# A change to a kernel

A Trainium2 kernel in raw Bass. Each change is traced through the code before it is run; then its result is given, and at the end why.

## The kernel

This version passes the check below. Parts that the changes do not touch are left out, as marked.

~~~python
from contextlib import ExitStack
import concourse.bass as bass
from concourse import mybir
ALU = mybir.AluOpType
ACT = mybir.ActivationFunctionType
AX = mybir.AxisListType
F32 = mybir.dt.float32
F32R = mybir.dt.float32r
U32 = mybir.dt.uint32
I32 = mybir.dt.int32
P = 128
BANK = 512
LN_EPS = 1e-5
def kernel_body(nc, x, ctx_t, wq, bq_t, wk, bk_t, wv, bv_t, wo, bo, router_w, router_b,
                                w1, b1_t, w2, b2, out):
    B, NQ, D = x.shape
    DC, NK = ctx_t.shape[1:]
    T = B * NQ
    TT = T // P
    KD = D // P
    KC = DC // P
    HEADS, HD = 16, D // 16
# ... lines 23 to 26 left out
    E, _, HID = w1.shape
# ... lines 28 to 30 left out
    CHUNKS = len(CHUNK_TILES)
    TILE0 = [sum(CHUNK_TILES[:c]) for c in range(CHUNKS)]
    KEY0 = [P * t for t in TILE0]
    KEYS = [min(NK, KEY0[c] + P * CHUNK_TILES[c]) - KEY0[c] for c in range(CHUNKS)]
# ... lines 35 to 38 left out
    HALF = P // 2
# ... lines 40 to 46 left out
    PROJ_BANKS = 3
    assert HALF_UNITS % PROJ_BANKS == 0
    HG = HID // (4 * P)
    HT = HID // P
    TOP_K = 2
    BLOCK = 2 * P
    BT = BLOCK // P
    assert T <= 2 * BLOCK
# ... lines 55 to 60 stand in the diff
    with ExitStack() as stack:
        def sb(name, shape, dt, where=stack):
            return where.enter_context(nc.sbuf_tensor(name, shape, dt))
        def sem(name):
            return stack.enter_context(nc.semaphore(name))
        ps = stack.enter_context(nc.psum_tensor("ps", [P, 8, BANK], F32))
        SCORE_BANK, PROJ_BANK, PV_BANK = 0, 4, 7
        ident = sb("ident", [P, P], F32)
        ones = sb("ones", [P, P], F32)
# ... lines 70 to 93 left out
        def place(name, shape, dt, where):
            n = 4
            for m in shape[1:]:
                n *= m
            used[0] += n
            return sb(name, shape, dt, where)
# ... lines 100 to 132 left out
        moe, used[0] = ExitStack(), 0
        w_raw = [None, place("w_raw1", [P, 2, 4, BANK], F32, moe)]
        w_hi = [place("w_hi0", [P, 2, 4, BANK], F32R, moe)]
# ... lines 136 to 145 left out
        w_hi.append(place("w_hi1", [P, 2, 4, BANK], F32R, moe))
        w_lo.append(place("w_lo1", [P, 2, 4, BANK], F32R, moe))
# ... lines 148 to 155 stand in the diff
        pad_to(LOW, "moe_pad", moe)
        acc = place("acc", [P, TT, D], F32, moe)
# ... lines 158 to 160 left out
        wo_raw = place("wo_raw", [P, KD, D], F32, stage2)
        wo_hi = place("wo_hi", [P, KD, D], F32R, stage2)
# ... lines 163 to 172 stand in the diff
        b1_sb = place("b1_sb", [P, E, HT], F32, moe)
        rb_bc = place("rb_bc", [P, E], F32, moe)
        assert used[0] <= LOW + 4 * (6 * KC * KEYS_PAD + 4 * KC * D)
        b2_sb = place("b2_sb", [E, D], F32, moe)
# ... lines 177 to 183 stand in the diff
        top = sb("top", [P, TT, 8], F32, moe)
        top_at = sb("top_at", [P, TT, 8], U32, moe)
# ... lines 186 to 189 left out
        keep = sb("keep", [P, TT, E], F32, moe)
# ... lines 191 to 194 left out
        gates = sb("gates", [P, TT, E], F32, moe)
# ... lines 196 to 205 stand in the diff
        sums = [sb(f"sums{i}", [P, PAD + E], F32, moe) for i in range(4)]
        past = sb("past", [P, TABLE, E], F32, moe)
        past_n = sb("past_n", [P, TABLE, E], F32, moe)
# ... lines 209 to 211 left out
        base = sb("base", [P, TABLE], F32, moe)
        table_f = sb("table_f", [P, TABLE + 1], F32, moe)
        table = sb("table", [P, TABLE + 1], I32, moe)
# ... lines 215 to 220 left out
        x_loaded, wq_loaded, bias_loaded, wkv_loaded = sem("x_loaded"), sem("wq_loaded"), sem("bias_loaded"), sem("wkv_loaded")
        ctx_loaded = [sem(f"ctx_loaded{i}") for i in range(2)]
        q_loaded, wo_loaded = sem("q_loaded"), sem("wo_loaded")
# ... lines 224 to 230 stand in the diff
        q_ready, q_done = sem("q_ready"), sem("q_done")
        var_ready, sd_ready, xn_ready = sem("var_ready"), sem("sd_ready"), sem("xn_ready")
        xt_ready, xt_high, xt_split = sem("xt_ready"), sem("xt_high"), sem("xt_split")
        vector_step = sem("vector_step")
        qbd_high, qbd_ready = sem("qbd_high"), sem("qbd_ready")
        ctx_high, ctx_split = sem("ctx_high"), sem("ctx_split")
        proj_ready, proj_high, proj_split = sem("proj_ready"), sem("proj_high"), sem("proj_split")
        scores_ready, part_max, negmax_ready = sem("scores_ready"), sem("part_max"), sem("negmax_ready")
        exp_done, total_ready, rinv_ready, diag_ready = sem("exp_done"), sem("total_ready"), sem("rinv_ready"), sem("diag_ready")
        pv_added, pv_pieces, rows_taken = sem("pv_added"), sem("pv_pieces"), sem("rows_taken")
        pt_ready, pt_high, pt_split = sem("pt_ready"), sem("pt_high"), sem("pt_split")
        pv_ready, pv_taken = sem("pv_ready"), sem("pv_taken")
        wo_high, wo_split, ot_high, ot_split = sem("wo_high"), sem("wo_split"), sem("ot_high"), sem("ot_split")
        x1_product = sem("x1_product")
        rw_high, rw_split, numbers_ready = sem("rw_high"), sem("rw_split"), sem("numbers_ready")
        logits_product, negtop_ready, eg_ready = sem("logits_product"), sem("negtop_ready"), sem("eg_ready")
# ... lines 247 to 260 stand in the diff
        KEY_UNITS = [0, 1]
# ... lines 262 to 273 left out
        def units_of(s):
            half, c = (1 - s // CHUNKS) if s >= 0 else 0, s % CHUNKS
# ... lines 276 to 285 left out
        def h_cols(c):
            return slice(c % 2 * BLOCK, (c % 2 + 1) * BLOCK)
# ... lines 288 to 294 stand in the diff
            return slice(PIECE * piece, PIECE * (piece + 1))
        def three_pass(pe, acc_ap, a_hi, a_lo, b_hi, b_lo, start, stop):
            pe.matmul(acc_ap, a_hi, b_hi, start=start, stop=False)
            pe.matmul(acc_ap, a_hi, b_lo, start=False, stop=False)
            return pe.matmul(acc_ap, a_lo, b_hi, start=False, stop=stop)
        block = stack.enter_context(nc.Block())
        @block.sync
        def _(sp):
# ... lines 303 to 356 left out
            def load_w1(e, g, slot):
# ... lines 358 to 360 left out
                sp.dma_start(w_raw[slot][:, 0], src).then_inc(w1_loaded[slot], 16)
            def load_w2(e, g, slot):
                src = w2_view[e, g] if isinstance(e, int) else \
                    w2_view[bass.ds(e, 1), g].rearrange("o p j d -> (o p) j d")
                sp.dma_start(w_raw[slot][:, 1], src).then_inc(w2_loaded[slot], 16)
            load_w1(0, 0, 0)
            load_w2(0, 0, 0)
# ... lines 368 to 373 stand in the diff
                expert = sp.value_load(table[0:1, bass.ds(b, 1)], min_val=0, max_val=E - 1)
                expert_next = sp.value_load(table[0:1, bass.ds(b + 1, 1)], min_val=0, max_val=E - 1)
                for g in range(HG):
                    owner_next = expert if g + 2 < HG else expert_next
                    sp.wait_ge(w1_split, pieces_done(b, g, PIECES - 1))
# ... lines 379 to 390 stand in the diff
            nc.gpsimd.memset(qbd_hi[:].bitcast(F32), 0.0).then_inc(zeroed, 1)
            nc.gpsimd.memset(qbd_lo[:].bitcast(F32), 0.0).then_inc(zeroed, 1)
            nc.gpsimd.memset(no_query[:], 0.0).then_inc(zeroed, 1)
            nc.gpsimd.memset(ones[:], 1.0).then_inc(zeroed, 1)
            nc.gpsimd.memset(ctx_raw[(CHUNKS - 1) % 2][:, :, KEYS[-1]:KEYS_EVEN[-1]], 0.0).then_inc(zeroed, 1)
            pool.wait_ge(zeroed, 6)
            nc.gpsimd.affine_select(out=ident[:], in_=ident[:], compare_op=ALU.not_equal, fill=1.0, base=0,
                                    pattern=[[-1, P]], channel_multiplier=1).then_inc(ident_ready, 1)
# ... lines 399 to 409 left out
            def place_queries(b, g):
                for half in range(2):
                    for quad in range(HPG):
                        rows, cols = slice(HD * quad, HD * (quad + 1)), slice(NQ * (quad % 2), NQ * (quad % 2 + 1))
# ... lines 414 to 447 left out
            nc.gpsimd.iota(expert_no[:], pattern=[[1, E]], base=0, channel_multiplier=0,
                           allow_small_or_imprecise_dtypes=True).then_inc(numbers_ready, 1)
            nc.gpsimd.tensor_copy(rw_hi[:], rw_raw[:]).then_inc(rw_high, 1)
            pool.wait_ge(rw_high, 1)
            nc.gpsimd.tensor_tensor(rw_lo[:], rw_raw[:], rw_hi[:].bitcast(F32), ALU.subtract).then_inc(rw_split, 1)
            nc.gpsimd.iota(slot_no[:], pattern=[[1, BLOCK]], base=0, channel_multiplier=0,
                           allow_small_or_imprecise_dtypes=True).then_inc(numbers_ready, 1)
            nc.gpsimd.iota(block_no[:], pattern=[[1, TABLE]], base=0, channel_multiplier=0,
# ... lines 456 to 463 stand in the diff
                nc.scalar.activation(warmed[:, i:i + 1], ones[:, 0:1], fn)
# ... lines 465 to 467 left out
            nc.scalar.copy(wq_hi[:], wq_raw[:]).then_inc(wq_high, 1)
# ... lines 469 to 474 left out
            def proj_high_part(unit, n, bank):
                kind, a, c = unit
                act.wait_ge(proj_ready, n + 1)
                if kind == "keys":
                    m = KEYS_EVEN[c]
                    for i in range(2):
                        rows = slice(i * HALF, (i + 1) * HALF)
# ... lines 482 to 488 left out
            def job_high(b, s, ks):
                for k in ks:
                    n = UNIT0[s % CHUNKS] + k
                    bank = PROJ_BANK + (n % PROJ_BANKS)
# ... lines 493 to 509 left out
            def take_rows(b, s):
                act.wait_ge(pv_pieces, STEPS * b + s + 1)
                nc.scalar.copy(rinv_rows[:], ps[:, PV_BANK, 2 * P:3 * P]).then_inc(rows_taken, 1)
# ... lines 513 to 516 left out
            def step(b, s, before, last=False):
                act.wait_ge(negmax_ready, STEPS * b + s + 1)
                w = KEY0[FULL]
                nc.scalar.activation(probs[:, 0:w].rearrange("p (c k) -> p c k", c=FULL),
                                     ps[:, SCORE_BANK:SCORE_BANK + FULL, 0:KEYS[0]], ACT.Exp,
                                     bias=negmax[:, 0:1], accum_out=rowsum[:, 0:1]).then_inc(exp_done, 1)
                nc.scalar.activation(probs[:, w:NK], ps[:, SCORE_BANK + FULL, 0:KEYS[FULL]], ACT.Exp,
                                     bias=negmax[:, 0:1], accum_out=rowsum[:, 1:2]).then_inc(exp_done, 1)
                has_job = not (last and s >= CHUNKS)
                if before is not None:
                    take_rows(*before)
                if has_job:
                    job_high(b, s, range(EARLY))
                for c in range(CHUNKS):
                    act.wait_ge(pt_ready, CHUNKS * (STEPS * b + s) + c + 1)
                    n = CHUNK_TILES[c]
                    nc.scalar.copy(pt_mix[:, TILE0[c]:TILE0[c] + n, 0, :],
                                   ps[:, SCORE_BANK + c, 0:n * P].rearrange("p (t r) -> p t r", t=n)
                                   ).then_inc(pt_high, 1)
                if has_job:
                    job_high(b, s, range(EARLY, UNITS[s % CHUNKS]))
                if last and s == CHUNKS:
                    act.wait_ge(pv_taken, STEPS * (B - 1) + 1)
                    context_high(slice(0, TILES_BEFORE * P))
                if last and s == CHUNKS + 1:
                    act.wait_ge(wo_loaded, 16)
                    nc.scalar.copy(wo_hi[:], wo_raw[:]).then_inc(wo_high, 1)
# ... lines 544 to 573 left out
            warm(ACT.Exp, 3)
# ... lines 575 to 581 stand in the diff
            last.then_inc(eg_ready, 1)
            for piece in range(PIECES):
                w1_high_piece(1, piece)
# ... lines 585 to 596 stand in the diff
                act.wait_ge(b1_set, b + 1)
                is_wide = act.value_load(wide[0:1, bass.ds(b, 1)], min_val=0, max_val=1)
                with act.If(is_wide > 0):
                    for c in range(HT):
                        act.wait_ge(h_ready, HT * b + c + 1)
# ... lines 602 to 604 left out
                        last.then_inc(h_high, 1)
# ... lines 606 to 610 left out
                        elif c % 4 == 2:
# ... lines 612 to 632 stand in the diff
                                cols = slice(i * P, (i + 1) * P)
                                last = nc.scalar.activation(h[:, cols], ps[:, turned_bank(i), cols], ACT.Relu,
                                                            bias=b1_cur[:, 0, 4 * g + i:4 * g + i + 1])
# ... lines 636 to 644 stand in the diff
            def step(ins):
                steps[0] += 1
                ins.then_inc(vector_step, 1)
                dve.wait_ge(vector_step, steps[0])
# ... lines 649 to 831 left out
            nc.vector.tensor_scalar(negtop[:], top[:, :, 0], -1.0, None, ALU.mult).then_inc(negtop_ready, 1)
# ... lines 833 to 838 left out
            step(last)
# ... lines 840 to 846 stand in the diff
            step(nc.vector.reciprocal(ginv[:], gsum[:]))
            for t in range(TT):
                last = nc.vector.tensor_scalar(gates[:, t, :], egk[:, t, :], ginv[:, t:t + 1], None, ALU.mult)
# ... lines 850 to 881 stand in the diff
                                                op0=ALU.is_gt, op1=ALU.add))
# ... lines 883 to 905 left out
            nc.vector.tensor_scalar(wide[:], left2[:], float(P), None, ALU.is_gt).then_inc(wide_ready, 1)
            gathered_low(0)
            for piece in range(PIECES):
# ... lines 909 to 930 stand in the diff
                        cols = h_cols(c)
                        dve.wait_ge(h_high, HT * b + c + 1)
                        nc.vector.tensor_tensor(h_lo[:, cols], h_f32[:, cols], h_hi[:, cols].bitcast(F32),
                                                ALU.subtract).then_inc(h_split, 1)
# ... lines 935 to 939 left out
                        elif c % 4 == 3:
# ... lines 941 to 966 stand in the diff
                                cols = slice(i * P, (i + 1) * P)
                                last = nc.vector.tensor_scalar(h[:, cols], ps[:, turned_bank(i), cols],
                                                               b1_cur[:, 0, 4 * g + i:4 * g + i + 1], 0.0, ALU.add, ALU.max)
                        last.then_inc(h_relu, 1)
                        dve.wait_ge(h_high, HT * b + 4 * g + 4)
                        dve.wait_ge(h_relu, HG * b + g + 1)
                        nc.vector.tensor_tensor(h_lo[:], h_f32[:], h_hi[:].bitcast(F32), ALU.subtract).then_inc(h_split, 4)
                        for piece in range(PIECES):
# ... lines 975 to 990 stand in the diff
                pe.wait_ge(xn_ready, n)
# ... lines 992 to 1005 left out
            def project(unit, n, bank):
                kind, a, c = unit
# ... lines 1008 to 1052 left out
            def step(b, s, before, last_batch=False):
                g, n = s // 2, STEPS * b + s
                if s % 2 == 0:
                    pe.wait_ge(qbd_ready, GROUPS * b + g + 1)
                    pe.wait_ge(proj_split, key_units_done(b, g))
                for c in range(CHUNKS):
                    if before is not None:
                        pe.wait_ge(pt_split, CHUNKS * (n - 1) + c + 1)
                    m = KEYS_EVEN[c]
                    cols = slice(KEY0[c], KEY0[c] + m)
                    pe.matmul(ps[:, SCORE_BANK + c, 0:m], qbd_hi[:, s, :], k_mix[:, s, cols], start=True, stop=False)
                    pe.matmul(ps[:, SCORE_BANK + c, 0:m], qbd_lo[:, s, :], k_mix[:, s, cols], start=False,
                              stop=True).then_inc(scores_ready, 1)
                if before is not None:
                    context(*before)
                has_job = not (last_batch and s >= CHUNKS)
                if has_job:
                    run_job(b, s, range(EARLY))
                if last_batch and s >= STEPS - 2:
                    output_projection(s - (STEPS - 2))
                for c in range(CHUNKS):
                    if c == 0 or c == FULL:
                        pe.wait_ge(exp_done, 2 * n + (1 if c == 0 else 2))
                    for i in range(CHUNK_TILES[c]):
                        r = rows_of(TILE0[c] + i)
                        key = KEY0[c] + i * P
                        last = pe.transpose(ps[0:r, SCORE_BANK + c, i * P:(i + 1) * P], probs[:, key:key + r], ident[:])
                    last.then_inc(pt_ready, 1)
                if has_job:
                    run_job(b, s, range(EARLY, UNITS[s % CHUNKS]))
                if last_batch and s == STEPS - 1:
                    output_projection(2)
# ... lines 1085 to 1100 left out
            last.then_inc(logits_product, 1)
            pe.wait_ge(logits_t_ready, 1)
# ... lines 1103 to 1124 stand in the diff
                    pe.wait_ge(h_split, HT * b + c - 1)
                cols = slice(i * P, (i + 1) * P)
                for k in range(KD):
# ... lines 1128 to 1134 stand in the diff
            def outputs(b, c, tiles):
                g, i = c // 4, c % 4
# ... lines 1137 to 1143 stand in the diff
                    last = three_pass(pe, ps[:, t, :], h_hi[:, rows], h_lo[:, rows],
# ... lines 1145 to 1224 stand in the diff
                    wide_block(b)
# ... lines 1226 to 1259 left out
~~~

## The check

Each version is built for the chip and then run in the instruction-level simulator with its race detector on. The run must end, and the outputs must be finite and agree with the reference within bounds. A version can fail by a data race, a semaphore race, a deadlock, NaN or inf, wrong values, a read of memory that it has not written, or a refusal by the build. The simulator fills memory that was never written with NaN and refuses most reads of bytes that still belong to an earlier tile. The race detector takes semaphore waits and drains, with what follows from them, as order. Queue order serves between TensorE's matmuls and transposes, except in the row-tile case below; on another engine it does not order a compute instruction's write after an earlier compute instruction's read, whatever the distance. It also counts as data races, when nothing orders them, two engines on one PSUM bank and 32-partition quadrant, reads included; two matmuls from different row tiles of one tiling mode into one bank and quadrant; and two Pool instructions in which different Q7 cores both read or both write the same 16 partitions, the cores being counted from each operand's start partition. A wait on an engine's compute instruction covers its earlier compute instructions. Most reads of SBUF or PSUM bytes last written under another tensor's name are refused, padding included.

## Change 1, to the kernel above

~~~diff
--- before.py
+++ after.py
@@ -55,6 +55,8 @@
     MAX_BLOCKS = (TOP_K * T + (E - 1) * (BLOCK - 1)) // BLOCK + 1
     TABLE = MAX_BLOCKS + 1
     q_dram = nc.dram_tensor("q_scratch", (D, T), F32, kind="Internal").ap()
+    xn_dram = nc.dram_tensor("xn_scratch", (T, D), F32, kind="Internal").ap()
+    out_flat = out.rearrange("b q d -> (b q) d")
     x_rows = x.rearrange("b q d -> (b q) d").rearrange("(t p) d -> p t d", p=P)
     out_rows = out.rearrange("b q d -> (b q) d").rearrange("(t p) d -> p t d", p=P)
     ctx_view = ctx_t.rearrange("b (c p) n -> b p c n", p=P)
@@ -148,8 +150,8 @@
         xn = place("xn", [P, TT, D], F32, moe)
         xt_hi = place("xt_hi", [P, KD, T], F32R, moe)
         xt_lo = place("xt_lo", [P, KD, T], F32R, moe)
-        sel = place("sel", [P, TT, BLOCK], F32R, moe)
-        sel_t = place("sel_t", [P, BT, T], F32R, moe)
+        sel = place("sel", [P, TT, BLOCK], F32, moe)
+        xg_raw = place("xg_raw", [P, BT, D], F32, moe)
         xg_hi = place("xg_hi", [P, KD, BLOCK], F32R, moe)
         xg_lo = place("xg_lo", [P, KD, BLOCK], F32R, moe)
         h_pre = place("h_pre", [P, BANK], F32, moe)
@@ -163,10 +165,8 @@
         wo_lo = place("wo_lo", [P, KD, D], F32R, stage2)
         stage2.close()
         used[0] = at
-        xn_hi = place("xn_hi", [P, TT, D], F32R, moe)
-        xn_lo = place("xn_lo", [P, TT, D], F32R, moe)
-        y_hi = place("y_hi", [P, BT, D], F32R, moe)
-        y_lo = place("y_lo", [P, BT, D], F32R, moe)
+        y_gated = place("y_gated", [P, BT, D], F32, moe)
+        place("stage2_rest", [P, 3 * KD - BT, D], F32, moe)
         rw_raw = place("rw_raw", [P, KD, E], F32, moe)
         rw_hi = place("rw_hi", [P, KD, E], F32R, moe)
         rw_lo = place("rw_lo", [P, KD, E], F32R, moe)
@@ -177,7 +177,13 @@
         before = place("before", [P, P], F32, moe)
         slot_no = place("slot_no", [P, BLOCK], F32, moe)
         b1_cur = sb("b1_cur", [P, 1, HT], F32, moe)
-        gate_cur = sb("gate_cur", [P, 1, TT], F32, moe)
+        who = sb("who", [P, TT, 2], F32, moe)
+        from_end = sb("from_end", [P, TT], F32, moe)
+        others = sb("others", [P, TT, E], F32, moe)
+        idx_next = sb("idx_next", [P, BT], U32, moe)
+        idx_cur = sb("idx_cur", [P, BT], U32, moe)
+        gate_next = sb("gate_next", [P, BT], F32, moe)
+        gate_cur = sb("gate_cur", [P, BT], F32, moe)
         key_cur = sb("key_cur", [P, 1, TT], F32, moe)
         logits_t = sb("logits_t", [E, T], F32, moe)
         logits = sb("logits", [P, TT, E], F32, moe)
@@ -196,10 +202,7 @@
         gates_e = sb("gates_e", [P, E, TT], F32, moe)
         gates_t = sb("gates_t", [E, T], F32, moe)
         block_no = sb("block_no", [P, TABLE], F32, moe)
-        seen = sb("seen", [P, TT + 1, E], F32, moe)
-        in_tile = sb("in_tile", [P, TT, E], F32, moe)
-        rank1 = sb("rank1", [P, TT, E], F32, moe)
-        rankk = sb("rankk", [P, TT, E], F32, moe)
+        count_sb = sb("count_sb", [P, E], F32, moe)
         rank_e = sb("rank_e", [P, E, TT], F32, moe)
         some = sb("some", [P, E], F32, moe)
         PAD = E // 2
@@ -224,7 +227,6 @@
         x1_loaded, bo_loaded, small_loaded = sem("x1_loaded"), sem("bo_loaded"), sem("small_loaded")
         w1_loaded = [sem(f"w1_loaded{i}") for i in range(2)]
         w2_loaded = [sem(f"w2_loaded{i}") for i in range(2)]
-        out_stored = sem("out_stored")
         q_stored = sem("q_stored")
         zeroed, ident_ready, psum_zeroed = sem("zeroed"), sem("ident_ready"), sem("psum_zeroed")
         wq_high, wq_split, wkv_high, wkv_split = sem("wq_high"), sem("wq_split"), sem("wkv_high"), sem("wkv_split")
@@ -247,14 +249,15 @@
         logits_t_ready, logits_turned, counts_taken = sem("logits_t_ready"), sem("logits_turned"), sem("counts_taken")
         gates_ready, gates_turned, gates_t_ready = sem("gates_ready"), sem("gates_turned"), sem("gates_t_ready")
         b2_product = sem("b2_product")
-        counts_product, table_ready, xn_high, xn_split = sem("counts_product"), sem("table_ready"), sem("xn_high"), sem("xn_split")
+        counts_product, table_ready, keep_ready = sem("counts_product"), sem("table_ready"), sem("keep_ready")
+        xn_stored, sums_stored, rows_moved, rows_issued = (sem(n) for n in ("xn_stored", "sums_stored", "rows_moved", "rows_issued"))
+        idx_product, idx_ready, xg_turned = sem("idx_product"), sem("idx_ready"), sem("xg_turned")
         wide_ready = sem("wide_ready")
         w1_high, w1_split, w2_high, w2_split = sem("w1_high"), sem("w1_split"), sem("w2_high"), sem("w2_split")
         h_relu, b1_set, gate_set, key_set, sel_ready = sem("h_relu"), sem("b1_set"), sem("gate_set"), sem("key_set"), sem("sel_ready")
-        sel_turned, sel_t_taken = sem("sel_turned"), [sem(f"sel_t_taken{i}") for i in range(BT)]
-        gather_ready, xg_high, xg_low = sem("gather_ready"), sem("xg_high"), sem("xg_low")
+        xg_high, xg_low = sem("xg_high"), sem("xg_low")
         h_ready, h_high, h_split = sem("h_ready"), sem("h_high"), sem("h_split")
-        y_ready, y_high, y_split, scatter_ready = sem("y_ready"), sem("y_high"), sem("y_split"), sem("scatter_ready")
+        y_ready = sem("y_ready")
         y_taken = sem("y_taken")
         def job_no(b, s):
             return CHUNKS + STEPS * b + s
@@ -288,7 +291,15 @@
         def rows_of(t):
             return P if t < KT - 1 else KLAST
         def turned_bank(i):
-            return 3 if i < 2 else 1
+            return 3 if i < 2 else 6
+        def hidden_bank(g):
+            return 2 if g % 2 == 0 else 7
+        def b2_bank(t):
+            return (0, 1, 6, 7)[t]
+        def rows_moved_by(b):
+            return 64 * b + 64
+        def y_taken_by(b):
+            return TT + BT * b
         def pieces_done(b, group, piece):
             return PIECES * (HG * b + group) + piece + 1
         def piece_of(piece):
@@ -368,6 +379,8 @@
             sp.wait_ge(pv_taken, STEPS * B + 1)
             load_w1(0, 1, 1)
             load_w2(0, 1, 1)
+            sp.wait_ge(xn_ready, 2 * TT)
+            sp.dma_start(xn_dram.rearrange("(t p) d -> p t d", p=P), xn[:]).then_inc(xn_stored, 16)
             sp.wait_ge(table_ready, 1)
             blocks = sp.value_load(table[0:1, TABLE:TABLE + 1], min_val=1, max_val=MAX_BLOCKS)
             with sp.Fori(0, blocks) as b:
@@ -379,12 +392,8 @@
                     load_w1(owner_next, (g + 2) % HG, g % 2)
                     sp.wait_ge(w2_split, pieces_done(b, g, PIECES - 1))
                     load_w2(owner_next, (g + 2) % HG, g % 2)
-            for i in range(2):
-                sp.wait_ge(w1_loaded[i], 16 * (HG // 2 * blocks + 1))
-                sp.wait_ge(w2_loaded[i], 16 * (HG // 2 * blocks + 1))
-            sp.wait_ge(y_taken, TT * (blocks + 1))
-            sp.dma_start(out_rows, acc[:]).then_inc(out_stored, 16)
-            sp.wait_ge(out_stored, 16)
+            sp.wait_ge(xn_stored, 16)
+            sp.wait_ge(sums_stored, 16)
         @block.gpsimd
         def _(pool):
             nc.gpsimd.memset(ident[:], 0.0).then_inc(zeroed, 1)
@@ -456,8 +465,45 @@
                            allow_small_or_imprecise_dtypes=True).then_inc(numbers_ready, 1)
             nc.gpsimd.affine_select(out=before[:], in_=ones[:], compare_op=ALU.is_gt, fill=0.0, base=0,
                                     pattern=[[1, P]], channel_multiplier=-1).then_inc(numbers_ready, 1)
-            pool.wait_ge(xn_high, 1)
-            nc.gpsimd.tensor_tensor(xn_lo[:], xn[:], xn_hi[:].bitcast(F32), ALU.subtract).then_inc(xn_split, 1)
+            nc.gpsimd.iota(who[:, :, 0], pattern=[[P, TT]], base=0, channel_multiplier=1,
+                           allow_small_or_imprecise_dtypes=True).then_inc(numbers_ready, 1)
+            nc.gpsimd.iota(from_end[:], pattern=[[P, TT]], base=1 - T, channel_multiplier=1,
+                           allow_small_or_imprecise_dtypes=True).then_inc(numbers_ready, 1)
+            def gather_rows(b, moved=None):
+                pool.wait_ge(xn_stored, 16)
+                pool.wait_ge(idx_ready, b + 1)
+                if moved is not None:
+                    pool.reg_add(moved, moved, 64)
+                for u in range(BT):
+                    nc.gpsimd.indirect_dma_start(xg_raw[:, u, :], None, xn_dram,
+                                                 bass.IndirectOffsetOnAxis(idx_next[:, u:u + 1], 0), bounds_check=T - 1,
+                                                 engine_sem=rows_issued).then_inc(rows_moved, 16)
+            def add_rows(b, moved, all_moved):
+                pool.wait_ge(sums_stored, 16)
+                pool.wait_ge(y_taken, y_taken_by(b + 1))
+                pool.wait_ge(gate_set, b + 1)
+                pool.wait_ge(rows_moved, moved)
+                pool.reg_add(all_moved, all_moved, 64)
+                for u in range(BT):
+                    nc.gpsimd.indirect_dma_start(out_flat, bass.IndirectOffsetOnAxis(idx_cur[:, u:u + 1], 0),
+                                                 y_gated[:, u, :], None, bounds_check=T - 1, compute_op=ALU.add,
+                                                 engine_sem=rows_issued).then_inc(rows_moved, 16)
+            gather_rows(0)
+            pool.wait_ge(y_taken, TT)
+            nc.gpsimd.dma_start(out_rows, acc[:]).then_inc(sums_stored, 16)
+            pool.wait_ge(table_ready, 1)
+            blocks = pool.value_load(table[0:1, TABLE:TABLE + 1], min_val=1, max_val=MAX_BLOCKS)
+            moved, all_moved = pool.alloc_register("moved"), pool.alloc_register("all_moved")
+            pool.reg_mov(moved, 0)
+            pool.reg_mov(all_moved, 32)
+            with pool.Fori(0, blocks) as b:
+                pool.wait_ge(xg_turned, 2 * b + 2)
+                gather_rows(b + 1, moved)
+                add_rows(b, moved, all_moved)
+            for i in range(2):
+                pool.wait_ge(w1_loaded[i], 16 * (HG // 2 * blocks + 1))
+                pool.wait_ge(w2_loaded[i], 16 * (HG // 2 * blocks + 1))
+            pool.wait_ge(rows_moved, all_moved)
         @block.scalar
         def _(act):
             def warm(fn, i):
@@ -575,7 +621,6 @@
             for k in range(KD):
                 act.wait_ge(xt_ready, KD + k + 1)
                 nc.scalar.copy(xt_hi[:, k, :], ps[:, 4 + k, :]).then_inc(xt_high, 1)
-            nc.scalar.copy(xn_hi[:], xn[:]).then_inc(xn_high, 1)
             act.wait_ge(negtop_ready, 1)
             for t in range(TT):
                 last = nc.scalar.activation(eg[:, t, :], logits[:, t, :], ACT.Exp, bias=negtop[:, t:t + 1])
@@ -585,12 +630,15 @@
             act.wait_ge(table_ready, 1)
             blocks = act.value_load(table[0:1, TABLE:TABLE + 1], min_val=1, max_val=MAX_BLOCKS)
             def gathered_high(b):
-                for k in range(KD):
-                    act.wait_ge(gather_ready, KD * b + k + 1)
-                    nc.scalar.copy(xg_hi[:, k, :], ps[:, 4 + k, 0:BLOCK]).then_inc(xg_high, 1)
-            def take_sel_t(b):
-                act.wait_ge(sel_turned, BT * b + 1)
-                nc.scalar.copy(sel_t[:, 0, :], ps[:, 6, :]).then_inc(sel_t_taken[0], 1)
+                for half in range(2):
+                    act.wait_ge(xg_turned, 2 * b + half + 1)
+                    nc.scalar.copy(xg_hi[:, 2 * half:2 * half + 2, :],
+                                   ps[:, 4 + half, :].rearrange("p (k s) -> p k s", k=2)).then_inc(xg_high, 1)
+            def gate_rows(b):
+                act.wait_ge(y_ready, BT * b + 1)
+                act.wait_ge(gate_set, b + 1)
+                act.wait_ge(rows_moved, rows_moved_by(b))
+                nc.scalar.activation(y_gated[:, 0, :], ps[:, 0, :], ACT.Identity, scale=gate_cur[:, 0:1]).then_inc(y_taken, 1)
             gathered_high(0)
             act.wait_ge(wide_ready, 1)
             with act.Fori(0, blocks) as b:
@@ -612,21 +660,16 @@
                             w2_high_piece(g + 1, 1, b)
                         elif c % 4 == 3:
                             w1_high_piece(g + 2, 0, b)
-                        if c == 0:
-                            take_sel_t(b)
                     w1_high_piece(HG + 1, 1, b)
-                    for t in range(BT):
-                        act.wait_ge(y_ready, BT * b + t + 1)
-                        nc.scalar.copy(y_hi[:, t, :], ps[:, t, :]).then_inc(y_high, 1)
+                    gathered_high(b + 1)
+                    gate_rows(b)
                 with act.Else():
                     for g in range(HG):
                         done = HT * b + 4 * g
                         act.wait_ge(h_ready, done + 2)
-                        nc.scalar.copy(h_pre[:], ps[:, 2, :]).then_inc(h_high, 2)
+                        nc.scalar.copy(h_pre[:], ps[:, hidden_bank(g), :]).then_inc(h_high, 2)
                         for piece in range(PIECES):
                             w1_high_piece(g + 2, piece, b)
-                        if g == 0:
-                            take_sel_t(b)
                         act.wait_ge(h_ready, done + 4)
                         for h in (h_f32, h_hi):
                             for i in range(2):
@@ -636,9 +679,8 @@
                         last.then_inc(h_high, 2)
                         for piece in range(PIECES):
                             w2_high_piece(g + 1, piece, b)
-                    act.wait_ge(y_ready, BT * (b + 1))
-                    nc.scalar.copy(y_hi[:, 0, :], ps[:, 0, :]).then_inc(y_high, BT)
-                gathered_high(b + 1)
+                    gathered_high(b + 1)
+                    gate_rows(b)
         @block.vector
         def _(dve):
             steps = [0]
@@ -840,7 +882,15 @@
             for t in range(TT):
                 last = nc.vector.scalar_tensor_tensor(out=keep[:, t, :], in0=expert_no[:], scalar=top_atf[:, t, 1:2],
                                                       in1=is_first[:, t, :], op0=ALU.is_equal, op1=ALU.add)
-            step(last)
+            last.then_inc(keep_ready, 1)
+            dve.wait_ge(keep_ready, 1)
+            dve.wait_ge(numbers_ready, 6)
+            nc.vector.scalar_tensor_tensor(out=others[:], in0=keep[:], scalar=1.0,
+                                           in1=from_end[:].rearrange("p (t o) -> p t o", o=1).broadcast_to([P, TT, E]),
+                                           op0=ALU.subtract, op1=ALU.mult).then_inc(vector_step, 1)
+            steps[0] += 1
+            for i in range(3):
+                nc.vector.memset(sums[i][:, 0:PAD], 0.0)
             dve.wait_ge(eg_ready, 1)
             step(nc.vector.tensor_tensor(egk[:], eg[:], keep[:], ALU.mult))
             step(nc.vector.tensor_reduce(gsum[:], egk[:], AX.X, ALU.add))
@@ -850,32 +900,48 @@
             last.then_inc(gates_ready, 1)
             dve.wait_ge(gates_ready, 1)
             step(nc.vector.tensor_copy(gates_e[:], gates[:].rearrange("p t e -> p e t")))
-            dve.wait_ge(counts_product, 2)
-            nc.vector.memset(seen[:, 0, :], 0.0)
-            nc.vector.tensor_copy(in_tile[:], ps[:, 2, TT * E:2 * TT * E].rearrange("p (t e) -> p t e", t=TT))
-            for i in range(3):
-                nc.vector.memset(sums[i][:, 0:PAD], 0.0)
-            step(nc.vector.tensor_scalar(rank1[:], ps[:, 2, 0:TT * E].rearrange("p (t e) -> p t e", t=TT), 1.0, None,
-                                         ALU.add))
-            for t in range(TT):
-                step(nc.vector.tensor_tensor(seen[:, t + 1, :], seen[:, t, :], in_tile[:, t, :], ALU.add))
-            step(nc.vector.tensor_tensor(rankk[:], rank1[:], seen[:, 0:TT, :], ALU.add))
-            step(nc.vector.tensor_tensor(rank1[:], rankk[:], keep[:], ALU.mult))
-            step(nc.vector.tensor_scalar(rank_e[:], rank1[:].rearrange("p t e -> p e t"), 1.0, None, ALU.subtract))
-            def select(b, ranks, first_rank):
+            dve.wait_ge(counts_product, 1)
+            step(nc.vector.tensor_tensor(rank_e[:], ps[:, 2, 0:TT * E].rearrange("p (t e) -> p e t", t=TT),
+                                         others[:].rearrange("p t e -> p e t"), ALU.add))
+            def select(b, ranks, first_rank, gate):
+                nc.vector.tensor_copy(who[:, :, 1], gate)
                 nc.vector.tensor_scalar(key_cur[:], ranks, first_rank, None, ALU.subtract).then_inc(key_set, 1)
                 dve.wait_ge(key_set, b + 1)
                 for t in range(TT):
                     last = nc.vector.tensor_scalar(sel[:, t, :], slot_no[:], key_cur[:, 0, t:t + 1], None, ALU.is_equal)
                 last.then_inc(sel_ready, 1)
+            def take_rows(b):
+                dve.wait_ge(idx_product, b + 1)
+                found = ps[:, 7, 0:2 * BT].rearrange("p (u i) -> p u i", i=2)
+                nc.vector.tensor_copy(idx_next[:], found[:, :, 0])
+                nc.vector.tensor_copy(gate_next[:], found[:, :, 1]).then_inc(idx_ready, 1)
+            def rows_in_use(b):
+                dve.wait_ge(idx_ready, b + 1)
+                dve.wait_ge(y_taken, y_taken_by(b))
+                dve.wait_ge(rows_issued, 2 * BT * b + BT)
+                nc.vector.tensor_copy(idx_cur[:], idx_next[:])
+                nc.vector.tensor_copy(gate_cur[:], gate_next[:]).then_inc(gate_set, 1)
             def gathered_low(b):
-                for k in range(KD):
-                    dve.wait_ge(xg_high, KD * b + k + 1)
-                    nc.vector.tensor_copy(xg_lo[:, k, :], ps[:, 4 + k, BLOCK:2 * BLOCK]).then_inc(xg_low, 1)
-            select(0, rank_e[:, 0:1, :], 0.0)
+                for half in range(2):
+                    dve.wait_ge(xg_high, 2 * b + half + 1)
+                    nc.vector.tensor_tensor(xg_lo[:, 2 * half:2 * half + 2, :],
+                                            ps[:, 4 + half, :].rearrange("p (k s) -> p k s", k=2),
+                                            xg_hi[:, 2 * half:2 * half + 2, :].bitcast(F32), ALU.subtract
+                                            ).then_inc(xg_low, 1)
+            def gate_rows(b):
+                dve.wait_ge(y_ready, BT * b + 2)
+                dve.wait_ge(gate_set, b + 1)
+                dve.wait_ge(rows_moved, rows_moved_by(b))
+                nc.vector.tensor_scalar(y_gated[:, 1, :], ps[:, 1, :], gate_cur[:, 1:2], None, ALU.mult).then_inc(y_taken, 1)
+            def no_rows(b):
+                dve.wait_ge(rows_moved, rows_moved_by(b))
+                nc.vector.memset(y_gated[:, 1, :], 0.0).then_inc(y_taken, 1)
+            select(0, rank_e[:, 0:1, :], 0.0, gates_e[:, 0, :])
             dve.wait_ge(gates_turned, 1)
             nc.vector.tensor_copy(gates_t[:], ps[0:E, 3, :]).then_inc(gates_t_ready, 1)
-            count = seen[:, TT, :]
+            step(nc.vector.tensor_copy(count_sb[:], ps[:, 2, TT * E:(TT + 1) * E]))
+            take_rows(0)
+            count = count_sb[:]
             step(nc.vector.tensor_scalar(some[:], count, 0.0, None, ALU.is_gt))
             step(nc.vector.memset(some[:, 0:1], 1.0))
             step(nc.vector.scalar_tensor_tensor(out=sums[0][:, PAD:], in0=count, scalar=float(BLOCK), in1=some[:],
@@ -909,22 +975,19 @@
                 w2_low_piece(0, piece)
             for t in range(TT):
                 dve.wait_ge(b2_product, t + 1)
-                nc.vector.tensor_tensor(acc[:, t, :], ps[:, t, :], acc[:, t, :], ALU.add).then_inc(y_taken, 1)
+                nc.vector.tensor_tensor(acc[:, t, :], ps[:, b2_bank(t), :], acc[:, t, :], ALU.add).then_inc(y_taken, 1)
             dve.wait_ge(table_ready, 1)
+            dve.wait_ge(wide_ready, 1)
             blocks = dve.value_load(table[0:1, TABLE:TABLE + 1], min_val=1, max_val=MAX_BLOCKS)
             for piece in range(PIECES):
                 w1_low_piece(1, piece)
-            def take_sel_t(b):
-                dve.wait_ge(sel_turned, BT * b + 2)
-                nc.vector.tensor_copy(sel_t[:, 1, :], ps[:, 7, :]).then_inc(sel_t_taken[1], 1)
             def select_next(b):
                 expert_next = dve.value_load(table[0:1, bass.ds(b + 1, 1)], min_val=0, max_val=E - 1)
-                select(b + 1, rank_e[:, bass.ds(expert_next, 1), :], base[:, bass.ds(b + 1, 1)])
+                select(b + 1, rank_e[:, bass.ds(expert_next, 1), :], base[:, bass.ds(b + 1, 1)],
+                       gates_e[:, bass.ds(expert_next, 1), :].rearrange("p o t -> p (o t)"))
             with dve.Fori(0, blocks) as b:
                 expert = dve.value_load(table[0:1, bass.ds(b, 1)], min_val=0, max_val=E - 1)
                 nc.vector.tensor_copy(b1_cur[:], b1_sb[:, bass.ds(expert, 1), :]).then_inc(b1_set, 1)
-                dve.wait_ge(y_taken, TT * (b + 1))
-                nc.vector.tensor_copy(gate_cur[:], gates_e[:, bass.ds(expert, 1), :]).then_inc(gate_set, 1)
                 is_wide = dve.value_load(wide[0:1, bass.ds(b, 1)], min_val=0, max_val=1)
                 with dve.If(is_wide > 0):
                     for c in range(HT):
@@ -941,26 +1004,26 @@
                             w2_low_piece(g + 1, 1, b)
                         elif c % 4 == 0 and c > 0:
                             w1_low_piece(g + 2, 0, b)
-                        if c == 1:
-                            take_sel_t(b)
+                        if c == 4:
+                            rows_in_use(b)
+                            select_next(b)
                         if c == HT // 2:
-                            select_next(b)
+                            take_rows(b + 1)
                     w1_low_piece(HG + 1, 0, b)
                     w1_low_piece(HG + 1, 1, b)
                     dve.sem_inc(h_relu, HG)
-                    for t in range(BT):
-                        dve.wait_ge(y_high, BT * b + t + 1)
-                        nc.vector.tensor_tensor(y_lo[:, t, :], ps[:, t, :], y_hi[:, t, :].bitcast(F32),
-                                                ALU.subtract).then_inc(y_split, 1)
+                    gathered_low(b + 1)
+                    gate_rows(b)
                 with dve.Else():
                     for g in range(HG):
                         if g > 0:
                             for piece in range(PIECES):
                                 w2_low_piece(g, piece, b)
-                        if g == 0:
-                            take_sel_t(b)
-                        if g == 2:
+                        if g == 1:
+                            rows_in_use(b)
                             select_next(b)
+                        if g == 3:
+                            take_rows(b + 1)
                         dve.wait_ge(h_ready, HT * b + 4 * g + 4)
                         for h in (h_f32, h_hi):
                             for i in range(2, 4):
@@ -975,16 +1038,8 @@
                             w1_low_piece(g + 2, piece, b)
                     for piece in range(PIECES):
                         w2_low_piece(HG, piece, b)
-                    dve.wait_ge(y_high, BT * (b + 1))
-                    nc.vector.tensor_tensor(y_lo[:, 0, :], ps[:, 0, :], y_hi[:, 0, :].bitcast(F32),
-                                            ALU.subtract).then_inc(y_split, BT)
-                gathered_low(b + 1)
-                dve.wait_ge(gate_set, b + 1)
-                for t in range(TT):
-                    dve.wait_ge(scatter_ready, TT * b + t + 1)
-                    bank = t if t < 2 else 2 + t
-                    nc.vector.scalar_tensor_tensor(out=acc[:, t, :], in0=ps[:, bank, :], scalar=gate_cur[:, 0, t:t + 1],
-                                                   in1=acc[:, t, :], op0=ALU.mult, op1=ALU.add).then_inc(y_taken, 1)
+                    no_rows(b)
+                    gathered_low(b + 1)
         @block.tensor
         def _(pe):
             def turn(src, bank0, n):
@@ -1103,22 +1158,35 @@
             for t in range(TT):
                 last = pe.transpose(ps[:, 1, t * E:(t + 1) * E], logits_t[:, t * P:(t + 1) * P], ident[0:E, 0:E])
             last.then_inc(logits_turned, 1)
+            pe.wait_ge(numbers_ready, 6)
+            pe.wait_ge(keep_ready, 1)
+            pe.matmul(ps[:, 2, 0:TT * E], before[:], keep[:].rearrange("p t e -> p (t e)"), start=True, stop=False)
+            for t in range(1, TT):
+                pe.matmul(ps[:, 2, t * E:TT * E], ones[:], keep[:, 0:TT - t, :].rearrange("p t e -> p (t e)"),
+                          start=False, stop=(t == TT - 1))
+            for t in range(TT):
+                last = pe.matmul(ps[:, 2, TT * E:(TT + 1) * E], ones[:], keep[:, t, :], start=(t == 0), stop=(t == TT - 1))
+            last.then_inc(counts_product, 1)
             pe.wait_ge(gates_ready, 1)
-            pe.wait_ge(numbers_ready, 4)
-            for i, m in enumerate([before, ones]):
-                pe.matmul(ps[:, 2, i * TT * E:(i + 1) * TT * E], m[:], keep[:].rearrange("p t e -> p (t e)"), start=True,
-                          stop=True).then_inc(counts_product, 1)
             for t in range(TT):
                 last = pe.transpose(ps[0:E, 3, t * P:(t + 1) * P], gates[:, t, :], ident[:])
             last.then_inc(gates_turned, 1)
-            def gather(b, ks=range(KD)):
+            def find_rows(b):
                 pe.wait_ge(sel_ready, b + 1)
-                for k in ks:
-                    for i, part in enumerate([xn_hi, xn_lo]):
-                        for t in range(TT):
-                            last = pe.matmul(ps[:, 4 + k, i * BLOCK:(i + 1) * BLOCK], part[:, t, k * P:(k + 1) * P],
-                                             sel[:, t, :], start=(t == 0), stop=(t == TT - 1))
-                    last.then_inc(gather_ready, 1)
+                for u in range(BT):
+                    for t in range(TT):
+                        last = pe.matmul(ps[:, 7, 2 * u:2 * u + 2], sel[:, t, u * P:(u + 1) * P], who[:, t, :],
+                                         start=(t == 0), stop=(t == TT - 1))
+                last.then_inc(idx_product, 1)
+            def turn_rows(b, moved):
+                pe.wait_ge(rows_moved, moved)
+                for half in range(2):
+                    for k in range(2):
+                        for u in range(BT):
+                            d = slice((2 * half + k) * P, (2 * half + k + 1) * P)
+                            last = pe.transpose(ps[:, 4 + half, k * BLOCK + u * P:k * BLOCK + (u + 1) * P],
+                                                xg_raw[:, u, d], ident[:])
+                    last.then_inc(xg_turned, 1)
             def hidden(b, c):
                 g, i = c // 4, c % 4
                 if c >= 2:
@@ -1128,7 +1196,7 @@
                     if i == 0:
                         pe.wait_ge(w1_split, pieces_done(b, g, k // PIECE))
                     if c == 0:
-                        pe.wait_ge(xg_low, KD * b + k + 1)
+                        pe.wait_ge(xg_low, 2 * b + k // 2 + 1)
                     last = three_pass(pe, ps[:, 2 + c % 2, 0:BLOCK], w_hi[g % 2][:, 0, k, cols], w_lo[g % 2][:, 0, k, cols],
                                       xg_hi[:, k, :], xg_lo[:, k, :], k == 0, k == KD - 1)
                 last.then_inc(h_ready, 1)
@@ -1137,7 +1205,7 @@
                 pe.wait_ge(w2_split, pieces_done(b, g, i // PIECE))
                 pe.wait_ge(h_split, HT * b + c + 1)
                 if c == 0:
-                    pe.wait_ge(y_taken, TT * (b + 1))
+                    pe.wait_ge(y_taken, y_taken_by(b))
                 for t in range(tiles):
                     first = c % 2 * BLOCK + t * P if tiles == BT else i * P
                     rows = slice(first, first + P)
@@ -1145,80 +1213,55 @@
                                       w_hi[g % 2][:, 1, i, :], w_lo[g % 2][:, 1, i, :], c == 0, c == HT - 1)
                     if c == HT - 1:
                         last.then_inc(y_ready, 1 if t < tiles - 1 else BT - t)
-            def scatter(b, tiles):
-                for t in range(TT):
-                    bank = t if t < 2 else 2 + t
-                    if t == 0:
-                        pe.wait_ge(y_split, BT * (b + 1))
-                    if t == 2:
-                        pe.wait_ge(xg_low, KD * (b + 1) + 2)
-                    rows = slice(t * P, (t + 1) * P)
-                    for u in range(tiles):
-                        pe.matmul(ps[:, bank, :], sel_t[:, u, rows], y_hi[:, u, :], start=(u == 0), stop=False)
-                        last = pe.matmul(ps[:, bank, :], sel_t[:, u, rows], y_lo[:, u, :], start=False,
-                                         stop=(u == tiles - 1))
-                    last.then_inc(scatter_ready, 1)
-            pe.wait_ge(xn_split, 1)
-            gather(0)
+            find_rows(0)
             pe.wait_ge(gates_t_ready, 1)
             for t in range(TT):
-                pe.matmul(ps[:, t, :], gates_t[:, t * P:(t + 1) * P], b2_sb[:], start=True,
+                if t == TT - 1:
+                    pe.wait_ge(idx_ready, 1)
+                pe.matmul(ps[:, b2_bank(t), :], gates_t[:, t * P:(t + 1) * P], b2_sb[:], start=True,
                           stop=True).then_inc(b2_product, 1)
+            turn_rows(0, 32)
             pe.wait_ge(table_ready, 1)
             blocks = pe.value_load(table[0:1, TABLE:TABLE + 1], min_val=1, max_val=MAX_BLOCKS)
-            pe.wait_ge(y_taken, TT)
             pe.wait_ge(wide_ready, 1)
-            def turn_sel(b):
-                for u in range(BT):
-                    for t in range(TT):
-                        last = pe.transpose(ps[:, 6 + u, t * P:(t + 1) * P], sel[:, t, u * P:(u + 1) * P].bitcast(F32),
-                                            ident[:])
-                    last.then_inc(sel_turned, 1)
-            def gather_next(b, ks):
-                for i in range(BT):
-                    pe.wait_ge(sel_t_taken[i], b + 1)
-                gather(b + 1, ks)
             def wide_block(b):
                 hidden(b, 0)
-                turn_sel(b)
                 for c in range(1, HT):
                     hidden(b, c)
+                    if c == HT // 2:
+                        find_rows(b + 1)
                     outputs(b, c - 1, BT)
+                turn_rows(b + 1, rows_moved_by(b))
                 outputs(b, HT - 1, BT)
-                gather_next(b, range(KD))
-                scatter(b, BT)
             def hidden_group(b, g):
-                if g > 0:
-                    pe.wait_ge(h_high, HT * b + 4 * g - 2)
+                if g == 3:
+                    pe.wait_ge(idx_ready, b + 2)
                 for k in range(KD):
                     pe.wait_ge(w1_split, pieces_done(b, g, k // PIECE))
                     if g == 0:
-                        pe.wait_ge(xg_low, KD * b + k + 1)
-                    last = three_pass(pe, ps[:, 2, :], xg_hi[:, k, 0:P], xg_lo[:, k, 0:P], w_hi[g % 2][:, 0, k, :],
+                        pe.wait_ge(xg_low, 2 * b + k // 2 + 1)
+                    last = three_pass(pe, ps[:, hidden_bank(g), :], xg_hi[:, k, 0:P], xg_lo[:, k, 0:P], w_hi[g % 2][:, 0, k, :],
                                       w_lo[g % 2][:, 0, k, :], k == 0, k == KD - 1)
                 last.then_inc(h_ready, 2)
             def turn_hidden(b, g):
                 pe.wait_ge(h_high, HT * b + 4 * g + 2)
-                if g == 0:
-                    pe.wait_ge(y_taken, TT * (b + 1))
                 for i in range(4):
                     cols = slice(i * P, (i + 1) * P)
                     last = pe.transpose(ps[:, turned_bank(i), cols], h_pre[:, cols], ident[:])
                 last.then_inc(h_ready, 2)
             def narrow_block(b):
                 hidden_group(b, 0)
-                turn_sel(b)
                 turn_hidden(b, 0)
                 for g in range(1, HG):
                     hidden_group(b, g)
+                    if g == 2:
+                        find_rows(b + 1)
                     for i in range(4):
                         outputs(b, 4 * (g - 1) + i, 1)
                     turn_hidden(b, g)
-                gather_next(b, range(KD - 1))
+                turn_rows(b + 1, rows_moved_by(b))
                 for i in range(4):
                     outputs(b, 4 * (HG - 1) + i, 1)
-                gather_next(b, range(KD - 1, KD))
-                scatter(b, 1)
             with pe.Fori(0, blocks) as b:
                 is_wide = pe.value_load(wide[0:1, bass.ds(b, 1)], min_val=0, max_val=1)
                 with pe.If(is_wide > 0):
~~~

### Trace

1. Hunks in order.
- DRAM: new `xn_dram`, view `out_flat`.
- SBUF: `sel` becomes F32; `xg_raw` replaces `sel_t`; `y_gated` and `stage2_rest` replace `xn_hi`, `xn_lo`, `y_hi`, `y_lo`; new `who`, `from_end`, `others`, `idx_next`, `idx_cur`, `gate_next`, `count_sb`; `gate_cur` is [P, BT].
- Semaphores: new `keep_ready`, `xn_stored`, `sums_stored`, `rows_moved`, `rows_issued`, `idx_product`, `idx_ready`, `xg_turned`.
- Helpers: `turned_bank` 3 or 6, `hidden_bank` 2 or 7, `b2_bank` 0, 1, 6, 7, `rows_moved_by`, `y_taken_by`.
- SP: stores `xn`; the final store goes.
- Pool: two iotas, indirect gathers, store of `acc`, indirect scatter-adds, a loop.
- ScalarE: `gathered_high` on banks 4, 5; `gate_rows` on bank 0.
- VectorE: `others`, `rank_e`, `select`, `take_rows`, `rows_in_use`, `gathered_low`, `gate_rows`, `no_rows`.
- TensorE: counts in bank 2, `find_rows` in bank 7, `turn_rows` in banks 4, 5; `scatter` goes.

2. Sizes. BLOCK = 256, BT = 2. `b2_bank` has four entries, so TT = 4, T = 512. `acc[:, t, :]` is added to a whole bank, so D = 512, KD = 4. Placed bytes per partition: `sel_t` 2·512·4 = 4096 against `xg_raw` 4096; the four removed tiles 8192+8192+4096+4096 = 24576 against (2 + 10)·512·4 = 24576. The layout keeps its size.

3. Counts in bank 2. The first matmul opens columns 0:4E with `start=True`; t = 1, 2, 3 add `keep` tiles 0:4−t onto columns tE:4E, so tile j receives the totals of all tiles below j. The second group starts after the first has stopped, and by the Trainium skill, PSUM — Partial Sum Buffer, a first matmul clears bits and leaves data. `rank_e` = rank + (keep − 1)·`from_end`, with `from_end` = token − 511 ≤ 0. For an unkept token n with k kept tokens before it the rank is k + 511 − n, which is at least the expert's count, since count ≤ k + 511 − n. For two unkept tokens n1 < n2 the ranks coincide only if k2 − k1 = n2 − n1, yet at most n2 − n1 − 1 kept tokens lie between. Ranks are distinct, and filler slots carry gate 0.

4. `rows_moved` in the prologue. `gather_rows(0)` issues two DMAs, each `.then_inc(rows_moved, 16)`; `turn_rows(0, 32)` waits for 32, the full sum. Pool issues nothing more on it before `pool.wait_ge(xg_turned, 2 * b + 2)`, which follows that wait. Sound.

5. Trip b = 0. `gather_rows(1, moved)` sets `moved` = 64 and issues two gathers: 64. `add_rows` waits `rows_moved >= 64` and also `y_taken >= y_taken_by(1)` = 6, which needs both `gate_rows(0)` or `no_rows(0)`, each behind its own wait for 64. Does TensorE's wait for 64 in `turn_rows(1, 64)` precede the scatters? It comes before the last `outputs`, hence before `y_ready`, which ScalarE's `gate_rows` waits on. The two scatters then raise the count to 96.

6. Trip b = 1. Scatters of block 0 (to 96) and gathers of block 2 (to 128) may be in flight together, but no wait names 96: all waiters use `rows_moved_by(1)` = 128, the sum of everything issued. Last trip: `all_moved` = 32 + 64·blocks, the full total. No wait on this semaphore is ambiguous.

7. The two scatters of one block. `for u in range(BT): indirect_dma_start(out_flat, IndirectOffsetOnAxis(idx_cur[:, u:u + 1], 0), y_gated[:, u, :], ..., compute_op=ALU.add)` are issued with no wait between them. The Trainium skill, DMA: Bandwidth & Descriptors, warns that an accumulate reads and later writes its destination with nothing holding the bytes, and that a repeated index loses data. Do u = 0 and u = 1 share a row? A slot matched by a token holds that token alone (step 3), so filled slots are disjoint. Is every slot filled? Ranks run from 0 to at most 511, and token 511, if unkept, has rank = count; an unkept token n has k + 511 − n, falling by one per unkept token, so the unkept ranks are exactly count..511. The ranks are a permutation of 0..511, and with base 0 or 256 all 256 slots are filled. The rows are disjoint for real blocks. The lines that form `base` are left out. Across blocks, the wait for `moved` = 128 covers the scatters of block 0; `sums_stored` covers the store of `acc`.

8. `y_taken` counting. Four increments from the b2 adds, then two per block from two engines; waits use 4 + 2b only. Can ScalarE's increment for block 0 precede the b2 adds? `y_ready` follows `outputs` at c = 0, which waits `y_taken >= 4`. Closed; block b+1 is fenced the same way.

9. `idx_next`. Gathers of block b read it; `take_rows(b + 1)` rewrites it. `rows_in_use(b)` waits `rows_issued >= 4b + 2`; further, `take_rows(b + 1)` follows waits on `h_high` or `h_ready` that descend from `turn_rows(b)`, which waited for those gathers' completion. VectorE's own read in `rows_in_use(b)` is followed by `dve.wait_ge(key_set, b + 2)` in `select`, which covers it.

10. `idx_cur`. Scatters of block b−1 read it; `rows_in_use(1)` waits `rows_issued >= 6`: issue order is gather 0 (2), gather 1 (4), scatter 0 (6). The count fits. What `engine_sem` signals, the Trainium skill does not say.

11. `select` and `who`. `select_next(b)` rewrites `who[:, :, 1]` and `sel` after `rows_in_use` waited `idx_ready >= b + 1`, an increment behind `idx_product`, so `find_rows(b)` has finished. `key_cur` was last read by the `sel` instructions, covered by that same later increment.

12. Bank 2, prologue. VectorE's `count_sb` copy is followed by `step`; `hidden(0, 0)` sits behind `table_ready`, which descends from it. The b2 matmuls use 0, 1, 6, 7; bank 7 waits `idx_ready >= 1`. Bank 6 held `xt` k = 2, read by the router path before `logits_product`; those lines are left out.

13. Bank 7, narrow block 0. `hidden_group(0, 1)` writes bank 7; VectorE's b2 add at t = 3 reads it. The removed lines include `pe.wait_ge(y_taken, TT)` and the wait in `turn_hidden`; the wait in `outputs` c = 0 comes after `hidden_group(0, 1)`. But that group waits `w1_split` for piece group 1, and `w1_low_piece(1, piece)` follows the b2 adds on VectorE; a wait on the later instruction covers them. `turn_hidden(0, 0)` writes bank 6 while the t = 2 add reads it: it waits `h_high >= 2`, behind `hidden_group(0, 0)`, behind `xg_low` (`gathered_low(0)`, before the adds) and `w1_split` of group 0. The position of `w1_low_piece(0, ·)` is left out; `load_w1(0, 0, 0)` is early and the printed stretch before the adds shows only `w2_low_piece(0)`, after them group 1. Nothing printed orders this transpose after the add. It is met if block 0 is narrow.

14. Narrow, later groups. `find_rows(b + 1)` at g = 2 writes bank 7 after `turn_hidden(b, 1)` waited `h_high` for ScalarE's copy. g = 3 waits `idx_ready >= b + 2`. g = 2 on bank 2 follows `turn_hidden(0)`. `turn_hidden(b, 1)` follows `outputs` waits on `h_split`. Block 0 belongs to expert 0; `wide` needs more than 128 tokens. With T·2 = 1024 assignments the mean count is 128 for E = 8, 64 for E = 16, so a narrow block 0 is plausible; E is not printed.

15. Forecast. The strongest fault is the unordered TensorE write of bank 6 in `turn_hidden(0, 0)` against VectorE's b2 add at t = 2, certain if block 0 is narrow. Second is the unfenced pair of scatter-adds on `out_flat`, row-disjoint but exposed. The semaphore counts close. A data race is expected first.

Verdict before the run: it fails with a data race (chance of passing: 27 in 100).

### Result

The version failed with a data race.

~~~text
RaceCondition: Single-core race (core 0)
WRITE(idx_cur) without proper synchronization with prior op READ(idx_cur) that updates rows_moved to 80, but this WRITE only waited on rows_moved >= 64.
Prior Instruction I-582 :  PL DMACopy out=[dt.float32@out_0_dram_set:[[512, 512], [1, 512]]] in=[dt.float32@y_gated_set:[[1024, 128], [1, 512]], dt.uint32@idx_cur_set:[[2, 128], [1, 1]], R[Pool_val_511_580]] queue=qPoolDynamic mode=Copy oob_is_err=True cce_op=AluOpType.add single_packet=False ant_dge_precooked=False  update:S[rows_moved]+=16 update:S[rows_issued]++1
Current Instruction I-3182 : DVE TensorCopy wait:S[rows_issued]>=R[DVE_tmp_3151] out=[dt.uint32@idx_cur_set:[[2, 128], [1, 2]]] in=[dt.uint32@idx_next_set:[[2, 128], [1, 2]]] 
~~~

## Trying a fix

The prior READ is the first scatter-add of block 0. Pool issues gathers 0 and 1 (`rows_moved` 64), then that scatter, 80, and its twin, 96. The WRITE is `nc.vector.tensor_copy(idx_cur[:], idx_next[:])` in `rows_in_use(1)`. Its added wait, `rows_issued >= 6`, counts those six DMAs as issued, which does not show that the scatters have read `idx_cur`; the 64 is VectorE's last wait on `rows_moved`, from block 0. Step 10 matched the count but left open what it proves. The repair needs completion of block b - 1's scatters: 64b + 32. `rows_moved_by(b)` would deadlock, since gather b + 1 needs `idx_ready` from the later `take_rows(b + 1)`. The same count includes gather b, so it also guards `idx_next`.

~~~diff
--- before.py
+++ after.py
@@ -919,5 +919,5 @@
                 dve.wait_ge(idx_ready, b + 1)
                 dve.wait_ge(y_taken, y_taken_by(b))
-                dve.wait_ge(rows_issued, 2 * BT * b + BT)
+                dve.wait_ge(rows_moved, 64 * b + 32)
                 nc.vector.tensor_copy(idx_cur[:], idx_next[:])
                 nc.vector.tensor_copy(gate_cur[:], gate_next[:]).then_inc(gate_set, 1)
~~~

At b = 0 the wait is 32, at b = 1 it is 96: every DMA issued so far. Gather b + 1 follows `idx_ready` from `take_rows(b + 1)` and scatter b follows `gate_set`, both behind this wait, so no later increment can fill the count, and nothing it counts depends on it. No space is added. The remaining risk is a hidden fault, such as bank 6 in a narrow block or the paired scatter-adds; block 0 raised neither before this message. Chance of passing: 77 in 100.

The patched version passed the check.

The pass confirms that completion of the scatters orders the overwrite of `idx_cur`; a chip run was not made. The patch cures the race that the message reports. The index copy and the `select_next` behind it no longer overlap those scatters. `engine_sem=rows_issued` stays in both loops with no waiter left. The forecast's risk of "bank 6 in a narrow block" was none: `b1_set` follows the b2 adds and precedes ScalarE's `h_high`.

## Why change 1 failed

The deciding rule comes from the message: a DMA's read of its index operand counts as finished at its completion update, not at the `engine_sem` increment. The Trainium skill, DMA: Bandwidth & Descriptors, names the completion semaphore as the ordering an author has. In the printed lines no DMA read an index tile before the change: TensorE moved the rows with `sel` and `sel_t`. Harm on a chip is unsettled (not run).

The trace in hindsight. The outcome was reached by a wrong cause. Step 10 held the real pair and counted correctly, but left `engine_sem` open, and step 15 did not rank it; the message settles that doubt for the checker.

Step 13 is false: "Nothing printed orders this transpose after the add." ScalarE's `act.wait_ge(b1_set, b + 1)` precedes its `h_high` increment, and VectorE raises `b1_set` after the four b2 adds, so `h_high >= 2` covers them. Step 15's strongest fault, "certain if block 0 is narrow", falls with it.

The patched version keeps those lines and the unfenced scatter pair, step 15's second suspect; the check passed with both. By step 7 the pair's rows are disjoint, so neither accumulate touches the other's bytes, provided that the left-out lines form `base` as that step assumes. Steps 7 and 12 rested on left-out lines, step 14 on a guess at E.

To carry over. When a change overwrites the index tile of an indirect DMA, check that the write is ordered after that DMA's full completion count on its `then_inc` semaphore, by the writer's own wait or through a wait of another engine that it follows; this checker did not accept the `engine_sem` increment. Before calling a PSUM bank unordered, follow the waits at the head of each engine's loop body as well.
